# A change to a kernel

A Trainium2 kernel in Tile. Each change is traced through the code before it is run; then its result is given, and at the end why.

## The inputs

The reference program's inputs, by name, type and shape:

~~~text
L0_attn_x: float32 [4, 512, 256]
L0_attn_Wq_down: float32 [256, 48]
L0_attn_q_norm_w: float32 [48]
L0_attn_Wq_up: float32 [48, 2048]
L0_attn_Wq_rope: float32 [256, 1024]
L0_attn_Wkv_down: float32 [256, 64]
L0_attn_kv_norm_w: float32 [64]
L0_attn_Wk_up: float32 [64, 2048]
L0_attn_Wv_up: float32 [64, 2048]
L0_attn_Wk_rope: float32 [256, 1024]
L0_attn_Wout: float32 [2048, 256]
L0_ffn_gate_w: float32 [16, 256]
L0_ffn_W1: float32 [16, 176, 256]
L0_ffn_W2: float32 [16, 256, 176]
L0_ffn_W3: float32 [16, 176, 256]
L0_ffn_Ws1: float32 [352, 256]
L0_ffn_Ws2: float32 [256, 352]
L0_ffn_Ws3: float32 [352, 256]
L0_c: float32 [4, 256]
L0_wmod: float32 [256, 1536]
~~~

## The kernel

This version passes the check below. Parts that the changes do not touch are left out, as marked.

~~~python
from collections import deque
from contextlib import ExitStack
import numpy as np
import concourse.bass as bass
import concourse.tile as tile
from concourse import mybir
from concourse.bass import ts
from concourse.masks import make_identity
from concourse._compat import with_exitstack
F32 = mybir.dt.float32
I32 = mybir.dt.int32
AF = mybir.ActivationFunctionType
ALU = mybir.AluOpType
AX = mybir.AxisListType
PSUM = bass.MemoryType.PSUM
DRAM = bass.MemoryType.DRAM
P = 128
B, S, D = 4, 512, 256
NT = S // P
KD = D // P
H, HD, RD = 16, 128, 64
NPAIR = H // 2
DQ, DKV = 48, 64
E, I = 16, 176
NG, TOPG, TOPK = 4, 2, 4
SH = 2 * I
NB = B * NT
T = B * S
I2 = I - P
NFS = (SH + P - 1) // P
LASTS = SH - (NFS - 1) * P
CAP = T
XS = E * CAP + P
NTILE = (T * TOPK + E * (P - 1)) // P
EARLY = -((E * (P - 1) - (T - S) * TOPK) // P)
ROW = D + 2
NOWHERE = 1 << 20
LN_EPS = 1e-5
# ... lines 39 to 45 stand in the diff
SWAP = [i ^ 1 for i in range(32)]
@with_exitstack
def adaln_block(ctx: ExitStack, tc: tile.TileContext, a: dict):
    nc = tc.nc
    const = ctx.enter_context(tc.tile_pool(name="const", bufs=1))
    ident = const.tile([P, P], F32, name="ident")
    make_identity(nc, ident)
    x = const.tile([P, B * NT, D], F32, name="x")
    gw = const.tile([P, KD, E], F32, name="gw")
    before = const.tile([P, E, E], F32, name="before")
    tri = const.tile([P, P], F32, name="tri")
    ones = const.tile([P, P], F32, name="ones")
    kth = const.tile([P, TOPK, E], F32, name="kth")
    first = const.tile([P, E], F32, name="first")
    number = const.tile([P, 1], F32, name="number")
    dest = const.tile([P, NB, TOPK], I32, name="dest")
    modT = const.tile([P, 4, B], F32, name="modT")
    run = const.tile([P, E], F32, name="run")
    zero = const.tile([1, S], F32, name="zero")
    nc.vector.memset(zero, 0.0)
    half = const.tile([P, 2 * NT], F32, name="half")
    nc.vector.memset(half, -0.5)
    dram = ctx.enter_context(tc.tile_pool(name="dram", bufs=1, space=DRAM))
    xs = dram.tile([XS, ROW], F32, name="xs")
    ys = dram.tile([T * TOPK, D], F32, name="ys")
    modd = dram.tile([B, 4, D], F32, name="modd")
    h2d = dram.tile([B, P, KD, S], F32, name="h2d")
    tabs = [dram.tile([n, 2], I32, name=f"tab{i}") for i, n in enumerate((EARLY, NTILE - EARLY))]
    fill = const.tile([P, ROW], F32, name="fill")
    taken = const.tile([P, E], F32, name="taken")
    psum = ctx.enter_context(tc.tile_pool(name="psum", bufs=2, space=PSUM))
    one = ctx.enter_context(tc.tile_pool(name="one", bufs=1))
    mw0 = ctx.enter_context(tc.tile_pool(name="mw0", bufs=MW[0]))
    x_dram = a["x"].rearrange("b (t p) d -> p (b t) d", p=P)
# ... lines 80 to 109 stand in the diff
            si = s[:, t : t + 2].unsqueeze(3).to_broadcast(shape)
# ... lines 111 to 140 stand in the diff
                nc.tensor.matmul(
# ... lines 142 to 147 stand in the diff
            nc.vector.tensor_scalar(s, s, 1.0, None, ALU.add)
# ... lines 149 to 157 stand in the diff
            ms.rearrange("p t (g e) -> p t g e", g=NG),
# ... lines 159 to 165 stand in the diff
        nc.vector.tensor_copy(upto[:, 0, :], run)
        for t in range(NT):
            nc.vector.tensor_tensor(upto[:, t + 1, :], upto[:, t, :], sel[:, t, :], ALU.add)
        nc.vector.tensor_copy(run, upto[:, NT, :])
        yield
# ... lines 171 to 176 stand in the diff
        )
        nc.vector.tensor_tensor(sel, sel, s, ALU.mult)
        tot = one.tile([P, NT], F32, tag="tot", name=f"tot_{b}")
        nc.vector.tensor_reduce(tot, sel, AX.X, ALU.add)
        rt = one.tile([P, NT], F32, tag="rt", name=f"rt_{b}")
        nc.vector.reciprocal(rt, tot)
# ... lines 183 to 194 stand in the diff
            nc.vector.tensor_tensor(
# ... lines 196 to 226 stand in the diff
        ni = small("ni", E, I32)
        v.tensor_scalar(ni, pn, float(P - 1) if late else 0.0, None, ALU.add)
        v.tensor_scalar(ni, ni, 7, None, ALU.arith_shift_right)
        n = small("n", E)
        v.tensor_copy(n, ni)
        if late:
# ... lines 233 to 238 stand in the diff
        v.tensor_tensor(ends, starts, n, ALU.add)
        done = small("done", E + 1)
        v.memset(done[:, 0:1], 1.0)
# ... lines 242 to 247 stand in the diff
            v.tensor_tensor(starts, starts, taken, ALU.subtract)
        else:
            v.tensor_scalar(taken, starts, -1.0, float(EARLY), ALU.mult, ALU.add)
            v.tensor_scalar(taken, taken, 0.0, None, ALU.max)
            v.tensor_tensor(taken, taken, n, ALU.min)
# ... lines 253 to 258 stand in the diff
        v.tensor_scalar(er[:, 1:2], er[:, 1:2], float(E * CAP), None, ALU.min)
        v.tensor_scalar(er[:, 0:1], er[:, 0:1], float(E - 1), None, ALU.min)
        ei = small("ei", 2, I32)
# ... lines 262 to 269 stand in the diff
        rope = aw.tile([P, 2, S], F32, name="rope")
        wqk = aw.tile([DQ, NPAIR, P], F32, name="wqk")
# ... lines 272 to 297 stand in the diff
            for t, n in ((before, "before"), (tri, "tri"), (ones, "ones"), (kth, "kth"), (first, "first"), (number, "number"), (dest, "dest")):
                nc.sync.dma_start(t, a[n])
            nc.sync.dma_start(fill, a["fill"])
            n = XS // P
# ... lines 302 to 340 stand in the diff
                    nc.tensor.matmul(
                        pq[:, i, :], wq[:, g * NPAIR + i, :], wk[:, g * NPAIR + i, :],
                        start=True, stop=True,
                    )
                nc.vector.tensor_scalar(
# ... lines 346 to 378 stand in the diff
                    nc.tensor.matmul(
# ... lines 380 to 389 stand in the diff
            nc.vector.tensor_scalar(ss[:, 0, :], ss[:, 0, :], 1.0 / DKV, RMS_EPS, ALU.mult, ALU.add)
# ... lines 391 to 420 stand in the diff
                d["qb"][j] = big.tile([P, 2, S], F32, tag="qb", name=f"qb_{b}_{j}")
            w, dst = (wqr, d["qb"][j]) if which == "q" else (wkr, d["kb"][j % 2])
            pp = psum.tile([P, S], F32, tag="proj", name=f"pp{which}_{b}_{j}")
            for k in range(KD):
# ... lines 425 to 447 stand in the diff
                pc, d["qb"][j][:, s, ts(t, P)], d["kb"][j % 2][:, s, :], start=True, stop=True
            )
            nm = tmp.tile([P, 1], F32, tag="nm", name=f"nm_{n}", bufs=4)
            nc.vector.tensor_reduce(nm, pc, AX.X, ALU.max, negate=True)
# ... lines 452 to 461 stand in the diff
            for t in range(NT):
                nc.tensor.transpose(pt[:, ts(t, P)], d["es"][s, t][:, ts(k, P)], ident)
            et = tmp.tile([P, S], F32, tag="et", name=f"et_{b}_{j}_{s}_{k}", bufs=8)
            if vector:
                nc.vector.tensor_copy(et, pt)
            else:
                nc.scalar.copy(et, pt)
            d["et"][s, k] = et
        def values(b, j, ks):
            d = st[b]
            if ks[0] == 0:
                d["cx"] = psum.tile([P, S], F32, tag="proj", name=f"cx_{b}_{j}")
            cx = d["cx"]
            for k in ks:
                for s in range(2):
                    nc.tensor.matmul(
# ... lines 478 to 486 stand in the diff
                d["po"] = [
                    psum.tile([P, 2, D], F32, tag=f"po{t2}", bufs=1, name=f"po_{b}_{t2}")
                    for t2 in range(NT // 2)
                ]
                for po in d["po"]:
                    nc.tensor.matmul(
                        po.rearrange("p t d -> p (t d)"), zero[:, 0:P], zero, start=True, stop=False
                    )
            for t in range(NT):
                nc.tensor.matmul(
# ... lines 497 to 565 stand in the diff
        late = int(i >= EARLY)
        at = i - EARLY * late
        _, (e, r) = nc.values_load_multi_w_load_instructions(
            tabs[late][at : at + 1, :], engines=[mybir.EngineType.SP], min_val=0, max_val=E * CAP,
            skip_runtime_bounds_check_because="both are clamped where they are computed",
        )
        e = nc.s_assert_within(
            e, 0, E - 1, skip_runtime_bounds_check_because="clamped where it is computed"
        )
        pool = mw0 if i % sum(MW) < MW[0] else mw
        we = pool.tile([P, KD * 2 * I + D], F32, tag="we", name=f"we_{i}")
        nc.sync.dma_start(we, a["we"][bass.ds(e, 1)].rearrange("o p n -> p (o n)"))
        wl = pool.tile([I2, D], F32, tag="wl", name=f"wl_{i}")
        nc.sync.dma_start(wl, a["wl"][bass.ds(e, 1)].rearrange("o p n -> p (o n)"))
        xt = pool.tile([P, ROW], F32, tag="xt", name=f"xt_{i}")
        d = nc.sync.dma_start(xt, xs[bass.ds(r, P), :])
        if not late:
            tc.declare_no_dep(d.ins, group="late", reason="the last batch's rows come behind these")
        return xt, we, wl
    def turn(xt, i):
        px = psum.tile([P, KD, P], F32, tag="st", bufs=4, name=f"px_{i}")
        for k in range(KD):
            nc.tensor.transpose(px[:, k, :], xt[:, ts(k, P)], ident)
        xT = mt.tile([P, KD, P], F32, tag="xT", name=f"xT_{i}", bufs=3)
        nc.vector.tensor_copy(xT, px)
        return xT
    def hidden(i, xT, we):
        ph = psum.tile([P, 2 * I], F32, tag="proj", name=f"ph_{i}")
        for k in range(KD):
            nc.tensor.matmul(
                ph, xT[:, k, :], we[:, k * 2 * I : (k + 1) * 2 * I],
                start=(k == 0), stop=(k == KD - 1),
# ... lines 598 to 600 left out
        nc.vector.tensor_tensor(g, g, ph[:, I:], ALU.mult)
        return g
    def back(i, g):
        pg = psum.tile([P, 2, P], F32, tag="st", bufs=4, name=f"pgT_{i}")
        nc.tensor.transpose(pg[:, 0, :], g[:, 0:P], ident)
        nc.tensor.transpose(pg[0:I2, 1, :], g[:, P:], ident)
        gT = mt.tile([P, 2, P], F32, tag="gT", name=f"gT_{i}")
        nc.scalar.copy(gT[:, 0, :], pg[:, 0, :])
        nc.vector.tensor_copy(gT[0:I2, 1, :], pg[0:I2, 1, :])
        return gT
    def output(i, gT, xt, we, wl):
        py = psum.tile([P, D], F32, tag=f"po{i % 2}", bufs=1, name=f"py_{i}")
        nc.tensor.matmul(py, gT[:, 0, :], we[:, KD * 2 * I :], start=True, stop=False)
        nc.tensor.matmul(py, gT[0:I2, 1, :], wl, start=False, stop=True)
        y = mt.tile([P, D], F32, tag="y", name=f"y_{i}", bufs=12)
        nc.scalar.activation(y, py, AF.Copy, scale=xt[:, D : D + 1])
        s = nc.gpsimd.indirect_dma_start(
            out=ys[:, :],
            out_offset=bass.IndirectOffsetOnAxis(ap=xt[:, D + 1 : D + 2].bitcast(I32), axis=0),
            in_=y, in_offset=None, bounds_check=T * TOPK - 1, oob_is_err=False,
        )
        tc.declare_no_dep(s.ins, group="out", reason="each row is written once")
        tc.add_to_no_dep_group("out", s.ins)
    loaded, turned, g = {}, {}, {}
    last = route(B - 1)
    for i in range(-2, NTILE):
        if i + 2 < NTILE:
            loaded[i + 2] = load(i + 2)
            turned[i + 2] = turn(loaded[i + 2][0], i + 2)
        if i >= 0:
            gT = back(i, g.pop(i))
        if 0 <= i + 1 < NTILE:
# ... lines 633 to 644 stand in the diff
    ws2 = mt.tile([P, NFS, D], F32, name="ws2", bufs=1)
    nc.sync.dma_start(ws2[:, 0 : NFS - 1, :], a["ws2"][0 : (NFS - 1) * P, :].rearrange("(f p) d -> p f d", p=P))
    nc.sync.dma_start(ws2[0:LASTS, NFS - 1, :], a["ws2"][(NFS - 1) * P : SH, :])
    gb = mt.tile([P, B, D], F32, name="gb", bufs=1)
    nc.sync.dma_start(gb, modd[:, 3, :].unsqueeze(0).to_broadcast([P, B, D]))
    h2T = {}
    for b in range(B):
        h2T[b] = mt.tile([P, KD, S], F32, name=f"h2_{b}", bufs=1)
        nc.sync.dma_start(h2T[b], h2d[b])
    def combine(t):
        yt = mt.tile([P, TOPK, D], F32, tag="yt", name=f"yt_{t}", bufs=4)
        nc.sync.dma_start(
            yt, ys[t * P * TOPK : (t + 1) * P * TOPK, :].rearrange("(p k) d -> p k d", k=TOPK)
        )
        nc.vector.tensor_tensor(yt[:, 0:2, :], yt[:, 0:2, :], yt[:, 2:4, :], ALU.add)
        nc.gpsimd.tensor_tensor(yt[:, 0, :], yt[:, 0, :], yt[:, 1, :], ALU.add)
        nc.vector.tensor_tensor(yt[:, 0, :], yt[:, 0, :], gb[:, t // NT, :], ALU.mult)
        nc.gpsimd.tensor_tensor(x[:, t, :], x[:, t, :], yt[:, 0, :], ALU.add)
    def shared(b):
        gs = []
        for f in range(NFS):
            m = P if f < NFS - 1 else LASTS
            p = [psum.tile([P, S], F32, tag=("st", "proj")[i], bufs=(4, 2)[i], name=f"ps{i}_{b}_{f}") for i in range(2)]
            for i in range(2):
                for k in range(KD):
                    nc.tensor.matmul(
                        p[i][0:m, :], ws13[:, k, i * SH + f * P : i * SH + f * P + m], h2T[b][:, k, :],
                        start=(k == 0), stop=(k == KD - 1),
                    )
            g = mt.tile([P, S], F32, tag="sg", name=f"sg_{b}_{f}", bufs=6)
            nc.scalar.activation(g[0:m, :], p[0][0:m, :], AF.Silu)
            nc.vector.tensor_tensor(g[0:m, :], g[0:m, :], p[1][0:m, :], ALU.mult)
            gs.append(g)
        for t in range(NT):
            pz = psum.tile([P, D], F32, tag="st", bufs=4, name=f"pz_{b}_{t}")
            for f in range(NFS):
                m = P if f < NFS - 1 else LASTS
                nc.tensor.matmul(
                    pz, gs[f][0:m, ts(t, P)], ws2[0:m, f, :], start=(f == 0), stop=(f == NFS - 1)
                )
            z = mt.tile([P, D], F32, tag="z", name=f"z_{b}_{t}", bufs=4)
            nc.vector.tensor_tensor(z, pz, gb[:, b, :], ALU.mult)
# ... lines 687 to 701 left out
def kernel(**inputs):
# ... lines 703 to 709 left out
    fill = np.zeros((P, ROW), np.float32)
    fill[:, D + 1] = np.full(P, NOWHERE, np.int32).view(np.float32)
    token = np.arange(T, dtype=np.int32).reshape(NB, P).T
    arrays = {
# ... lines 714 to 718 left out
        "kvn": np.tile(v["L0_attn_kv_norm_w"], 2).reshape(P, 1),
# ... lines 720 to 753 left out
~~~

## The check

Each version is built for the chip and then run in the instruction-level simulator with its race detector on. The run must end, and the outputs must be finite and agree with the reference within bounds. A version can fail by a data race, a semaphore race, a deadlock, NaN or inf, wrong values, a read of memory that it has not written, or a refusal by the build. The simulator fills memory that was never written with NaN and refuses most reads of bytes that still belong to an earlier tile. Tile gives a tile its slot at its first write; tiles of one tag take their slots in the order in which the code first writes them, while other ready work may be reordered; a deadlock over slots is found when the kernel is built. The race detector takes semaphore waits and drains, with what follows from them, as order. Queue order serves between TensorE's matmuls and transposes, except in the row-tile case below; on another engine it does not order a compute instruction's write after an earlier compute instruction's read, whatever the distance. It also counts as data races, when nothing orders them, two engines on one PSUM bank and 32-partition quadrant, reads included; two matmuls from different row tiles of one tiling mode into one bank and quadrant; and two Pool instructions in which different Q7 cores both read or both write the same 16 partitions, the cores being counted from each operand's start partition. A wait on an engine's compute instruction covers its earlier compute instructions. Most reads of SBUF or PSUM bytes last written under another tensor's name are refused, padding included.

## Change 1, to the kernel above

~~~diff
--- before.py
+++ after.py
@@ -39,7 +39,9 @@
 RMS_EPS = 1e-6
 FLIPS = {1: ((0, 0), (0, 1), (0, 2)), 2: ((0, 3), (1, 0), (1, 1)), 5: ((1, 2), (1, 3))}
 VALUES = {6: (0, 1), 7: (2, 3)}
-ROUTE_AT = (0, 4, 5, 6, 12)
+SCALED_BY_ACT = (3, 4, 6, 7)
+DOWN_IN, ROUTE_IN = (0, 3), (1, 2, 6, 7)
+ROUTE_STEPS = 2
 MW = (3, 7)
 THETA = 10000.0
 SCALE = (HD + RD) ** -0.5
@@ -80,30 +82,35 @@
     out_dram = a["out"].rearrange("b (t p) d -> p (b t) d", p=P)
     def rsqrt(out, var, n):
         nc.gpsimd.tensor_tensor(out, var, half[:, 0:n], ALU.pow)
-    def norm(pool, b, name, tag):
+    def norm(pool, b, name, tag, out):
         st = pool.tile([P, NT, 6], F32, tag="st", name=f"st_{name}")
         mv = pool.tile([P, NT, 2], F32, tag="mv", name=f"mv_{name}")
         for t in range(NT):
             nc.vector.bn_stats(st[:, t, :], x[:, b * NT + t, :])
             nc.vector.bn_aggr(mv[:, t, :], st[:, t, :])
+            yield
         ve = pool.tile([P, NT], F32, tag="ve", name=f"ve_{name}")
         nc.vector.tensor_scalar(ve, mv[:, :, 1], LN_EPS, None, ALU.add)
         rs = pool.tile([P, NT], F32, tag="rs", name=f"rs_{name}")
         rsqrt(rs, ve, NT)
         xn = pool.tile([P, NT, D], F32, tag=tag, name=f"xn_{name}")
+        out.append(xn)
+        yield
         for t in range(NT):
             nc.vector.tensor_scalar(
                 xn[:, t, :], x[:, b * NT + t, :], mv[:, t, 0:1], rs[:, t : t + 1],
                 ALU.subtract, ALU.mult,
             )
-        return xn
+            if t % 2:
+                yield
     routed = {}
     rows = {}
     def spread(b):
         rows[b] = one.tile([P, 3, D], F32, tag="rows", name=f"rows_{b}", bufs=2)
         nc.sync.dma_start(rows[b], modd[b : b + 1, 0:3, :].to_broadcast([P, 3, D]))
-    def rank(name, s, n):
+    def rank(name, s, n, out):
         r = one.tile([P, NT, n], F32, tag="rk", name=f"rk_{name}")
+        out.append(r)
         for t in range(0, NT, 2):
             shape = [P, 2, n, n]
             sj = s[:, t : t + 2].unsqueeze(2).to_broadcast(shape)
@@ -111,30 +118,39 @@
             gr = one.tile(shape, F32, tag="gr", name=f"gr_{name}_{t}")
             eq = one.tile(shape, F32, tag="eq", name=f"eq_{name}_{t}")
             nc.vector.tensor_tensor(gr, sj, si, ALU.is_gt)
+            if n > NG:
+                yield
             nc.vector.tensor_tensor(eq, sj, si, ALU.is_equal)
+            if n > NG:
+                yield
             nc.vector.tensor_tensor(
                 eq, eq, before[:, 0:n, 0:n].unsqueeze(1).to_broadcast(shape), ALU.mult
             )
+            if n > NG:
+                yield
             nc.vector.tensor_tensor(gr, gr, eq, ALU.add)
+            if n > NG:
+                yield
             nc.vector.tensor_reduce(r[:, t : t + 2], gr, AX.X, ALU.add)
-        return r
+            yield
     def route(b):
-        xn = norm(one, b, f"f{b}", "xnf")
+        xn = []
+        yield from norm(one, b, f"f{b}", "xnf", xn)
+        xn = xn[0]
         h2T = one.tile([P, KD, S], F32, tag="h2T", name=f"h2T_{b}")
-        nc.gpsimd.tensor_tensor(
-            xn, xn, rows[b][:, 2, :].unsqueeze(1).to_broadcast([P, NT, D]), ALU.mult
-        )
         for t in range(NT):
+            nc.gpsimd.tensor_tensor(xn[:, t, :], xn[:, t, :], rows[b][:, 2, :], ALU.mult)
             nc.gpsimd.tensor_tensor(xn[:, t, :], xn[:, t, :], rows[b][:, 1, :], ALU.add)
-        yield
+        for _ in range(3):
+            yield
         for k in range(KD):
             pt = psum.tile([P, S], F32, tag="st", bufs=4, name=f"pf_{b}_{k}")
             for t in range(NT):
                 nc.tensor.transpose(pt[:, ts(t, P)], xn[:, t, ts(k, P)], ident)
+            yield
             nc.vector.tensor_copy(h2T[:, k, :], pt)
-            if k == KD - 1:
-                nc.sync.dma_start(h2d[b], h2T)
-            yield
+        nc.sync.dma_start(h2d[b], h2T)
+        yield
         pg = psum.tile([P, NT, E], F32, tag="st", bufs=4, name=f"pgate_{b}")
         for t in range(NT):
             for k in range(KD):
@@ -142,6 +158,7 @@
                     pg[:, t, :], h2T[:, k, ts(t, P)], gw[:, k, :],
                     start=(k == 0), stop=(k == KD - 1),
                 )
+        yield
         s = one.tile([P, NT, E], F32, tag="s", name=f"s_{b}")
         if b < B - 1:
             nc.scalar.activation(s, pg, AF.Exp, scale=-1.0)
@@ -149,9 +166,12 @@
             nc.vector.reciprocal(s, s)
         else:
             nc.scalar.activation(s, pg, AF.Sigmoid)
+        yield
         gs = one.tile([P, NT, NG], F32, tag="gs", name=f"gs_{b}")
         nc.vector.tensor_reduce(gs, s.rearrange("p t (g e) -> p t g e", g=NG), AX.X, ALU.max)
-        gm = rank(f"g{b}", gs, NG)
+        gm = []
+        yield from rank(f"g{b}", gs, NG, gm)
+        gm = gm[0]
         nc.vector.tensor_scalar(gm, gm, float(TOPG), None, ALU.is_lt)
         ms = one.tile([P, NT, E], F32, tag="ms", name=f"ms_{b}")
         nc.vector.tensor_tensor(
@@ -159,7 +179,9 @@
             s.rearrange("p t (g e) -> p t g e", g=NG),
             gm.unsqueeze(3).to_broadcast([P, NT, NG, E // NG]), ALU.mult,
         )
-        r = rank(f"e{b}", ms, E)
+        r = []
+        yield from rank(f"e{b}", ms, E, r)
+        r = r[0]
         sel = one.tile([P, NT, E], F32, tag="sel", name=f"sel_{b}")
         nc.vector.tensor_scalar(sel, r, float(TOPK), None, ALU.is_lt)
         upto = one.tile([P, NT + 1, E], F32, tag="upto", name=f"upto_{b}")
@@ -171,6 +193,7 @@
         pp = psum.tile([P, NT, E], F32, tag="st", bufs=4, name=f"ppos_{b}")
         nc.tensor.matmul(pp, tri, sel, start=True, stop=False)
         nc.tensor.matmul(pp, ones, upto[:, 0:NT, :], start=False, stop=True)
+        yield
         sv = one.tile([P, NT, 2, E], F32, tag="sv", name=f"sv_{b}")
         nc.vector.tensor_tensor(
             sv[:, :, 0, :], pp, first.unsqueeze(1).to_broadcast([P, NT, E]), ALU.add
@@ -183,12 +206,14 @@
         nc.vector.tensor_tensor(
             sv[:, :, 1, :], sel, rt.unsqueeze(2).to_broadcast([P, NT, E]), ALU.mult
         )
+        yield
         shape = [P, NT, TOPK, E]
         eq = one.tile(shape, F32, tag="eq", name=f"eqk_{b}")
         nc.vector.tensor_tensor(
             eq, r.unsqueeze(2).to_broadcast(shape), kth.unsqueeze(1).to_broadcast(shape),
             ALU.is_equal,
         )
+        yield
         sw = one.tile([P, 2, NT, TOPK], F32, tag="sw", name=f"sw_{b}")
         for i in range(2):
             m = one.tile(shape, F32, tag="gr", name=f"mk_{b}_{i}")
@@ -196,31 +221,35 @@
                 m, eq, sv[:, :, i, :].unsqueeze(2).to_broadcast(shape), ALU.mult
             )
             nc.vector.tensor_reduce(sw[:, i], m, AX.X, ALU.add)
+            yield
         si = one.tile([P, NT, TOPK], I32, tag="si", name=f"si_{b}", bufs=2)
         nc.vector.tensor_copy(si, sw[:, 0])
-        routed[b] = xn, sw, si
-    def dispatch(b, t):
-        xn, sw, si = routed[b]
-        h = one.tile([P, TOPK, ROW], F32, tag="hr", name=f"hr_{b}_{t}", bufs=2)
-        nc.vector.tensor_copy(
-            h[:, :, 0:D], xn[:, t, :].unsqueeze(1).to_broadcast([P, TOPK, D])
-        )
-        nc.vector.tensor_copy(h[:, :, D], sw[:, 1, t, :])
-        nc.vector.tensor_copy(h[:, :, D + 1].bitcast(I32), dest[:, b * NT + t, :])
-        for k in range(TOPK):
-            i = nc.gpsimd.indirect_dma_start(
-                out=xs[:, :],
-                out_offset=bass.IndirectOffsetOnAxis(ap=si[:, t, k : k + 1], axis=0),
-                in_=h[:, k, :], in_offset=None, bounds_check=XS - 1, oob_is_err=False,
+        for t in range(NT):
+            h = one.tile([P, TOPK, ROW], F32, tag="hr", name=f"hr_{b}_{t}", bufs=2)
+            nc.vector.tensor_copy(
+                h[:, :, 0:D], xn[:, t, :].unsqueeze(1).to_broadcast([P, TOPK, D])
             )
-            tc.declare_no_dep(i.ins, group="scatter", reason="each row is written once")
-            tc.add_to_no_dep_group("scatter", i.ins)
-            if b == B - 1:
-                tc.add_to_no_dep_group("late", i.ins)
+            nc.vector.tensor_copy(h[:, :, D], sw[:, 1, t, :])
+            nc.vector.tensor_copy(h[:, :, D + 1].bitcast(I32), dest[:, b * NT + t, :])
+            for k in range(TOPK):
+                i = nc.gpsimd.indirect_dma_start(
+                    out=xs[:, :],
+                    out_offset=bass.IndirectOffsetOnAxis(ap=si[:, t, k : k + 1], axis=0),
+                    in_=h[:, k, :], in_offset=None, bounds_check=XS - 1, oob_is_err=False,
+                )
+                tc.declare_no_dep(i.ins, group="scatter", reason="each row is written once")
+                tc.add_to_no_dep_group("scatter", i.ins)
+                if b == B - 1:
+                    tc.add_to_no_dep_group("late", i.ins)
+            for _ in range(3):
+                yield
+        if b >= B - 2:
+            yield from schedule(b - B + 2)
     def schedule(late):
         n_tiles = NTILE - EARLY if late else EARLY
         pn = psum.tile([P, E], F32, tag="st", bufs=4, name=f"pn_{late}")
         nc.tensor.matmul(pn, ones, run, start=True, stop=True)
+        yield
         def small(name, w, dt=F32):
             return one.tile([P, w], dt, tag=f"sch_{name}", name=f"{name}_{late}")
         v = nc.vector
@@ -233,6 +262,7 @@
             v.tensor_tensor(n, n, taken, ALU.subtract)
         m = one.tile([P, E, E], F32, tag="gr", name=f"m_{late}")
         v.tensor_tensor(m, before, n.unsqueeze(1).to_broadcast([P, E, E]), ALU.mult)
+        yield
         starts = small("starts", E)
         v.tensor_reduce(starts, m, AX.X, ALU.add)
         ends = small("ends", E)
@@ -242,6 +272,7 @@
         v.tensor_scalar(done[:, 1:], ends, number, None, ALU.is_le)
         er = small("er", 2)
         v.tensor_reduce(er[:, 0:1], done[:, 1:], AX.X, ALU.add)
+        yield
         its = small("its", E)
         v.tensor_tensor(its, done[:, 0:E], done[:, 1:], ALU.subtract)
         if late:
@@ -253,6 +284,7 @@
         v.tensor_tensor(its, its, starts, ALU.mult)
         past = small("past", 1)
         v.tensor_reduce(past, its, AX.X, ALU.add)
+        yield
         v.tensor_tensor(past, number, past, ALU.subtract)
         v.tensor_scalar(past, past, float(P), None, ALU.mult)
         v.scalar_tensor_tensor(er[:, 1:2], er[:, 0:1], float(CAP), past, ALU.mult, ALU.add)
@@ -262,8 +294,13 @@
         v.tensor_copy(ei, er)
         nc.sync.dma_start(tabs[late], ei[0:n_tiles, :])
     order = ExitStack()
+    order.enter_context(
+        tc.manual_schedule(engines={getattr(mybir.EngineType, e) for e in ("PE", "DVE", "Activation", "SP")})
+    )
     with ExitStack() as actx:
         aw = actx.enter_context(tc.tile_pool(name="aw", bufs=1))
+        big = actx.enter_context(tc.tile_pool(name="big", bufs=2))
+        tmp = actx.enter_context(tc.tile_pool(name="tmp", bufs=2))
         wdown = aw.tile([P, KD, DKV + DQ], F32, name="wdown")
         wqr = aw.tile([P, KD, H * RD], F32, name="wqr")
         wkr = aw.tile([P, KD, H * RD], F32, name="wkr")
@@ -272,26 +309,36 @@
         wvo = aw.tile([P, NPAIR, D], F32, name="wvo")
         qn = aw.tile([DQ, 1], F32, name="qn")
         kvn = aw.tile([P, 1], F32, name="kvn")
-        with tc.tile_pool(name="setup", bufs=1) as sp:
-            cT = sp.tile([P, KD, B], F32, name="cT")
-            wmod = sp.tile([P, KD, 6 * D], F32, name="wmod")
-            wq = sp.tile([P, H, DQ], F32, name="wq")
-            wk = sp.tile([P, H, DKV], F32, name="wk")
-            wv = sp.tile([P, H, DKV], F32, name="wv")
-            wo = sp.tile([P, H, D], F32, name="wo")
-            nc.sync.dma_start(cT, a["cT"].rearrange("(k p) b -> p k b", p=P))
-            nc.sync.dma_start(x[:, 0:NT, :], x_dram[:, 0:NT, :])
-            nc.scalar.dma_start(wmod, a["wmod"].rearrange("(k p) n -> p k n", p=P))
-            nc.sync.dma_start(wdown, a["wdown"].rearrange("(k p) n -> p k n", p=P))
-            nc.sync.dma_start(qn, a["qn"])
-            nc.sync.dma_start(kvn, a["kvn"])
-            nc.scalar.dma_start(wq, a["wqT"].rearrange("(h p) r -> p h r", p=P))
-            nc.scalar.dma_start(wk, a["wkT"].rearrange("(h p) r -> p h r", p=P))
-            nc.sync.dma_start(wqr, a["wqr"].rearrange("(k p) n -> p k n", p=P))
-            nc.sync.dma_start(wkr, a["wkr"].rearrange("(k p) n -> p k n", p=P))
-            nc.sync.dma_start(rope, a["rope"])
-            nc.scalar.dma_start(wv, a["wvT"].rearrange("(h p) r -> p h r", p=P))
-            nc.scalar.dma_start(wo, a["wo"].rearrange("(h p) d -> p h d", p=P))
+        cT = aw.tile([P, KD, B], F32, name="cT")
+        sc = aw.tile([P, KD, B], F32, name="sc")
+        wm = a["wmod"].rearrange("(k p) n -> p k n", p=P)
+        wmod = [one.tile([P, KD, 2 * D], F32, tag="xnf", name="wmod0")]
+        wq = one.tile([P, H, DQ], F32, tag="h2T", name="wq")
+        wk = big.tile([P, H, DKV], F32, tag="qb", name="wk")
+        wv = [tmp.tile([P, H // 2, DKV], F32, tag="e", name=f"wv{i}", bufs=12) for i in range(2)]
+        wo = [tmp.tile([P, 2, D], F32, tag="et", name=f"wo{i}", bufs=8) for i in range(NPAIR)]
+        nc.sync.dma_start(cT, a["cT"].rearrange("(k p) b -> p k b", p=P))
+        nc.sync.dma_start(x[:, 0:NT, :], x_dram[:, 0:NT, :])
+        nc.sync.dma_start(wmod[0], wm[:, :, 0 : 2 * D])
+        nc.sync.dma_start(wdown, a["wdown"].rearrange("(k p) n -> p k n", p=P))
+        nc.sync.dma_start(kvn, a["kvn"])
+        nc.sync.dma_start(qn, a["qn"])
+        nc.sync.dma_start(wqr, a["wqr"].rearrange("(k p) n -> p k n", p=P))
+        nc.sync.dma_start(wq, a["wqT"].rearrange("(h p) r -> p h r", p=P))
+        nc.sync.dma_start(wk, a["wkT"].rearrange("(h p) r -> p h r", p=P))
+        nc.sync.dma_start(rope, a["rope"])
+        nc.sync.dma_start(wkr, a["wkr"].rearrange("(k p) n -> p k n", p=P))
+        wvT = a["wvT"].rearrange("(h p) r -> p h r", p=P)
+        woT = a["wo"].rearrange("(h p) d -> p h d", p=P)
+        for i in range(2):
+            nc.sync.dma_start(wv[i], wvT[:, ts(i, H // 2), :])
+        for i in range(NPAIR):
+            nc.sync.dma_start(wo[i], woT[:, ts(i, 2), :])
+        nc.vector.memset(run, 0.0)
+        def rest():
+            for i in range(2):
+                wmod.append(big.tile([P, KD, 2 * D], F32, tag=f"kb{i}", name=f"wmod{i + 1}"))
+                nc.sync.dma_start(wmod[-1], wm[:, :, (2 + 2 * i) * D : (4 + 2 * i) * D])
             for b in range(1, B):
                 nc.sync.dma_start(x[:, ts(b, NT), :], x_dram[:, ts(b, NT), :])
             nc.sync.dma_start(gw, a["gw"].rearrange("(k p) n -> p k n", p=P))
@@ -302,39 +349,19 @@
             xsv = xs.rearrange("(p n) c -> p n c", p=P)
             for i in range(0, n, 32):
                 m = min(32, n - i)
-                nc.sync.dma_start(xsv[:, i : i + m, :], fill.unsqueeze(1).to_broadcast([P, m, ROW]))
-            nc.vector.memset(run, 0.0)
-            sc = sp.tile([P, KD, B], F32, name="sc")
+                nc.gpsimd.dma_start(xsv[:, i : i + m, :], fill.unsqueeze(1).to_broadcast([P, m, ROW]))
+        def modulate():
             nc.scalar.activation(sc, cT, AF.Silu)
             pm = psum.tile([P, 4, B], F32, tag="st", bufs=4, name="pm")
             for m in range(4):
                 for k in range(KD):
                     nc.tensor.matmul(
-                        pm[:, m, :], wmod[:, k, ts(m, P)], sc[:, k, :],
+                        pm[:, m, :], wmod[0][:, k, ts(m, P)], sc[:, k, :],
                         start=(k == 0), stop=(k == KD - 1),
                     )
             nc.vector.tensor_copy(modT, pm)
             nc.vector.tensor_scalar(modT[:, 2:4, :], modT[:, 2:4, :], 1.0, None, ALU.add)
-            def gate_floor(g, sign):
-                nc.vector.tensor_scalar(sign, g, 0.0, 2.0, ALU.is_ge, ALU.mult)
-                nc.vector.tensor_scalar(sign, sign, -1.0, None, ALU.add)
-                nc.vector.tensor_tensor(g, g, sign, ALU.mult)
-                nc.vector.scalar_tensor_tensor(g, g, 0.25, sign, ALU.max, ALU.mult)
-            mod = sp.tile([B, 4, D], F32, name="mod")
-            for i in range(2):
-                pg = psum.tile([B, 2, D], F32, tag="proj", name=f"pg_{i}")
-                for k in range(KD):
-                    nc.tensor.matmul(
-                        pg.rearrange("b i d -> b (i d)"), sc[:, k, :],
-                        wmod[:, k, (2 + 2 * i) * D : (4 + 2 * i) * D],
-                        start=(k == 0), stop=(k == KD - 1),
-                    )
-                nc.vector.tensor_copy(mod[:, 2 * i : 2 * i + 2, :], pg)
-            nc.vector.tensor_scalar(mod[:, 2], mod[:, 2], 1.0, None, ALU.add)
-            for i in (0, 3):
-                sgn = sp.tile([B, D], F32, tag="sgn", name=f"sgn_{i}")
-                gate_floor(mod[:, i], sgn)
-            nc.sync.dma_start(modd, mod)
+        def absorb():
             for g in range(2):
                 pq = psum.tile([DQ, NPAIR, DKV], F32, tag="st", bufs=4, name=f"pwqk_{g}")
                 for i in range(NPAIR):
@@ -346,33 +373,56 @@
                     wqk[:, ts(g, NPAIR // 2), :].rearrange("p j (i r) -> p (j i) r", i=2),
                     pq, qn, SCALE, ALU.mult, ALU.mult,
                 )
-            nc.gpsimd.tensor_scalar(wqr, wqr, SCALE, None, ALU.mult)
+        def gates():
             for g in range(NPAIR // 2):
-                pv = psum.tile([P, 2, D], F32, tag="proj", name=f"pwvo_{g}")
+                pv = psum.tile([P, 2, D], F32, tag="st", bufs=4, name=f"pwvo_{g}")
                 for i in range(2):
                     for s in range(2):
                         h = 4 * g + 2 * i + s
                         nc.tensor.matmul(
-                            pv[s * 64 : (s + 1) * 64, i, :], wv[:, h, :], wo[:, h, :],
-                            start=True, stop=True,
+                            pv[s * 64 : (s + 1) * 64, i, :], wv[h // NPAIR][:, h % NPAIR, :],
+                            wo[h // 2][:, h % 2, :], start=True, stop=True,
                         )
+                yield
                 nc.vector.tensor_scalar(wvo[:, ts(g, 2), :], pv, kvn, None, ALU.mult)
-        big = actx.enter_context(tc.tile_pool(name="big", bufs=2))
-        tmp = actx.enter_context(tc.tile_pool(name="tmp", bufs=2))
+            mod = one.tile([B, 4, D], F32, tag="h2T", name="mod")
+            for i in range(2):
+                pg = psum.tile([B, 2, D], F32, tag="st", bufs=4, name=f"pg_{i}")
+                for k in range(KD):
+                    nc.tensor.matmul(
+                        pg.rearrange("b i d -> b (i d)"), sc[:, k, :], wmod[1 + i][:, k, :],
+                        start=(k == 0), stop=(k == KD - 1),
+                    )
+                yield
+                nc.vector.tensor_copy(mod[:, 2 * i : 2 * i + 2, :], pg)
+            nc.vector.tensor_scalar(mod[:, 2], mod[:, 2], 1.0, None, ALU.add)
+            for i in (0, 3):
+                yield
+                g = mod[:, i]
+                sign = tmp.tile([B, D], F32, tag="sign", name=f"sign_{i}", bufs=1)
+                nc.vector.tensor_scalar(sign, g, 0.0, 2.0, ALU.is_ge, ALU.mult)
+                nc.vector.tensor_scalar(sign, sign, -1.0, None, ALU.add)
+                nc.vector.tensor_tensor(g, g, sign, ALU.mult)
+                nc.vector.scalar_tensor_tensor(g, g, 0.25, sign, ALU.max, ALU.mult)
+            nc.sync.dma_start(modd, mod)
         st = {}
         def down(b):
             hT = big.tile([P, KD, S], F32, tag="hT", name=f"hT_{b}")
-            xn = norm(one, b, f"a{b}", "xna")
-            yield
+            kb = [big.tile([P, 2, S], F32, tag=f"kb{i}", name=f"kb{i}_{b}") for i in range(2)]
+            d = st[b] = dict(hT=hT, kb=kb, qb={}, e={}, et={}, ctxT={})
+            xn = []
+            yield from norm(one, b, f"a{b}", "xna", xn)
+            xn = xn[0]
             for k in range(KD):
                 pt = psum.tile([P, S], F32, tag="st", bufs=4, name=f"pt_{b}_{k}")
                 for t in range(NT):
                     nc.tensor.transpose(pt[:, ts(t, P)], xn[:, t, ts(k, P)], ident)
+                yield
                 nc.vector.tensor_scalar(
                     hT[:, k, :], pt, modT[:, 2 + k, b : b + 1], modT[:, k, b : b + 1],
                     ALU.mult, ALU.add,
                 )
-                yield
+            yield
             pd = psum.tile([P, NT, DKV + DQ], F32, tag="st", bufs=4, name=f"pd_{b}")
             for t in range(NT):
                 for k in range(KD):
@@ -380,10 +430,12 @@
                         pd[:, t, :], hT[:, k, ts(t, P)], wdown[:, k, :],
                         start=(k == 0), stop=(k == KD - 1),
                     )
+            yield
             cr = one.tile([P, NT, DKV + DQ], F32, tag="cr", name=f"cr_{b}")
             nc.scalar.copy(cr, pd)
             sq = one.tile([P, NT, DKV + DQ], F32, tag="sq", name=f"sq_{b}")
             nc.vector.tensor_tensor(sq, cr, cr, ALU.mult)
+            yield
             ss = one.tile([P, 2, NT], F32, tag="ss", name=f"ss_{b}")
             nc.vector.tensor_reduce(ss[:, 0, :], sq[:, :, 0:DKV], AX.X, ALU.add)
             nc.vector.tensor_reduce(ss[:, 1, :], sq[:, :, DKV:], AX.X, ALU.add)
@@ -391,30 +443,32 @@
             nc.vector.tensor_scalar(ss[:, 1, :], ss[:, 1, :], 1.0 / DQ, RMS_EPS, ALU.mult, ALU.add)
             rr = one.tile([P, 2, NT], F32, tag="rr", name=f"rr_{b}")
             rsqrt(rr.rearrange("p c t -> p (c t)"), ss.rearrange("p c t -> p (c t)"), 2 * NT)
-            ckv = big.tile([P, NT, 2, DKV], F32, tag="ckv", name=f"ckv_{b}")
+            yield
+            ckv = d["ckv"] = big.tile([P, NT, 2, DKV], F32, tag="ckv", name=f"ckv_{b}")
             rk = rr[:, 0, :].unsqueeze(2).to_broadcast([P, NT, DKV])
             for i in range(2):
                 nc.vector.tensor_tensor(ckv[:, :, i, :], cr[:, :, 0:DKV], rk, ALU.mult)
+            yield
+            pk = psum.tile([P, S], F32, tag="st", bufs=4, name=f"pk_{b}")
+            for t in range(NT):
+                nc.tensor.transpose(pk[:, ts(t, P)], ckv[:, t].rearrange("p i r -> p (i r)"), ident)
             cq = one.tile([P, NT, DQ], F32, tag="cq", name=f"cq_{b}")
             nc.vector.tensor_tensor(
                 cq, cr[:, :, DKV:], rr[:, 1, :].unsqueeze(2).to_broadcast([P, NT, DQ]), ALU.mult
             )
             yield
-            pk = psum.tile([P, S], F32, tag="st", bufs=4, name=f"pk_{b}")
-            for t in range(NT):
-                nc.tensor.transpose(pk[:, ts(t, P)], ckv[:, t].rearrange("p i r -> p (i r)"), ident)
-            kb = [big.tile([P, 2, S], F32, tag=f"kb{i}", name=f"kb{i}_{b}") for i in range(2)]
-            for i in range(2):
-                for s in range(2):
-                    r = slice(s * 64, s * 64 + 64)
-                    nc.vector.tensor_scalar(kb[i][r, s, :], pk[r, :], kvn[r, :], None, ALU.mult)
-            yield
             pc = psum.tile([DQ, S], F32, tag="st", bufs=4, name=f"pc_{b}")
             for t in range(NT):
                 nc.tensor.transpose(pc[:, ts(t, P)], cq[:, t, :], ident)
-            cqT = big.tile([DQ, S], F32, tag="cqT", name=f"cqT_{b}")
+            for s in range(2):
+                r = slice(s * 64, s * 64 + 64)
+                nc.vector.tensor_scalar(kb[0][r, s, :], pk[r, :], kvn[r, :], None, ALU.mult)
+            yield
+            for s in range(2):
+                r = slice(s * 64, s * 64 + 64)
+                nc.scalar.activation(kb[1][r, s, :], pk[r, :], AF.Copy, scale=kvn[r, :])
+            cqT = d["cqT"] = big.tile([DQ, S], F32, tag="cqT", name=f"cqT_{b}")
             nc.scalar.copy(cqT, pc)
-            st[b] = dict(hT=hT, ckv=ckv, kb=kb, cqT=cqT, qb={}, e={}, et={}, ctxT={})
         def turned(b, j, which):
             d = st[b]
             if which == "q":
@@ -425,23 +479,28 @@
                 nc.tensor.matmul(
                     pp, w[:, k, ts(j, P)], d["hT"][:, k, :], start=(k == 0), stop=(k == KD - 1)
                 )
-            t1 = tmp.tile([P, S], F32, tag="t1", name=f"t1{which}_{b}_{j}")
-            t2 = tmp.tile([P, S], F32, tag="t2", name=f"t2{which}_{b}_{j}", bufs=1)
-            nc.vector.tensor_tensor(t1, pp, rope[:, 0, :], ALU.mult)
-            nc.vector.tensor_tensor(t2, pp, rope[:, 1, :], ALU.mult)
-            t3 = tmp.tile([P, S], F32, tag="t3", name=f"t3{which}_{b}_{j}", bufs=1)
-            nc.vector.stream_shuffle(t3, t2, SWAP)
-            nc.gpsimd.tensor_tensor(dst[0:64, 1, :], t1[0:64, :], t3[0:64, :], ALU.add)
-            nc.gpsimd.tensor_tensor(dst[64:128, 0, :], t1[64:128, :], t3[64:128, :], ALU.add)
+            def after():
+                t1 = tmp.tile([P, S], F32, tag="t1", name=f"t1{which}_{b}_{j}")
+                t2 = tmp.tile([P, S], F32, tag="t2", name=f"t2{which}_{b}_{j}", bufs=1)
+                nc.vector.tensor_tensor(t2, pp, rope[:, 1, :], ALU.mult)
+                t3 = tmp.tile([P, S], F32, tag="t3", name=f"t3{which}_{b}_{j}", bufs=1)
+                nc.vector.tensor_tensor(t1, pp, rope[:, 0, :], ALU.mult)
+                nc.vector.stream_shuffle(t3, t2, SWAP)
+                nc.gpsimd.tensor_tensor(dst[0:64, 1, :], t1[0:64, :], t3[0:64, :], ALU.add)
+                nc.gpsimd.tensor_tensor(dst[64:128, 0, :], t1[64:128, :], t3[64:128, :], ALU.add)
+            return after
         def absorbed(b, j):
             d = st[b]
             qb = d["qb"][j]
             pa = psum.tile([P, S], F32, tag="proj", name=f"pa_{b}_{j}")
             nc.tensor.matmul(pa, wqk[:, j, :], d["cqT"], start=True, stop=True)
-            nc.scalar.copy(qb[0:64, 0, :], pa[0:64, :])
-            nc.scalar.copy(qb[64:128, 1, :], pa[64:128, :])
-        def scores(b, j, s, t):
+            def after():
+                nc.scalar.copy(qb[0:64, 0, :], pa[0:64, :])
+                nc.scalar.copy(qb[64:128, 1, :], pa[64:128, :])
+            return after
+        def scores(b, j, slot):
             d = st[b]
+            s, t = divmod(slot, NT)
             n = f"{b}_{j}_{s}_{t}"
             pc = psum.tile([P, S], F32, tag="st", bufs=4, name=f"psc_{n}")
             nc.tensor.matmul(
@@ -452,10 +511,15 @@
             e = tmp.tile([P, S], F32, tag="e", name=f"e_{n}", bufs=12)
             den = tmp.tile([P, 1], F32, tag="den", name=f"den_{n}", bufs=4)
             nc.scalar.activation(e, pc, AF.Exp, bias=nm, accum_out=den)
-            rd = tmp.tile([P, 1], F32, tag="rd", name=f"rd_{n}", bufs=4)
-            nc.vector.reciprocal(rd, den)
-            nc.vector.tensor_scalar(e, e, rd, None, ALU.mult)
             d["e"][s, t] = e
+            def after():
+                rd = tmp.tile([P, 1], F32, tag="rd", name=f"rd_{n}", bufs=4)
+                nc.vector.reciprocal(rd, den)
+                if slot in SCALED_BY_ACT:
+                    nc.scalar.activation(e, e, AF.Copy, scale=rd)
+                else:
+                    nc.vector.tensor_scalar(e, e, rd, None, ALU.mult)
+            return after
         def flip(b, j, s, k, vector=False):
             d = st[b]
             pt = psum.tile([P, S], F32, tag="st", bufs=4, name=f"ptr_{b}_{j}_{s}_{k}")
@@ -478,9 +542,11 @@
                         cx[s * 64 : s * 64 + 64, :], d["ckv"][:, k, 0, :], d["et"][s, k],
                         start=(k == 0), stop=(k == NT - 1),
                     )
-            if ks[-1] == NT - 1:
-                d["ctxT"][j] = big.tile([P, S], F32, tag="ctxT", name=f"ctxT_{b}_{j}")
-                nc.vector.tensor_copy(d["ctxT"][j], cx)
+            def after():
+                if ks[-1] == NT - 1:
+                    d["ctxT"][j] = big.tile([P, S], F32, tag="ctxT", name=f"ctxT_{b}_{j}")
+                    nc.scalar.copy(d["ctxT"][j], cx)
+            return after
         def project(b, j):
             d = st[b]
             if j == 0:
@@ -497,69 +563,94 @@
                     d["po"][t // 2][:, t % 2, :], d["ctxT"][j][:, ts(t, P)], wvo[:, j, :],
                     start=False, stop=(j == NPAIR - 1 and t % 2 == 1),
                 )
-            if j == NPAIR - 1:
-                for t2 in range(NT // 2):
-                    o = one.tile([P, 2, D], F32, tag="o", name=f"o_{b}_{t2}", bufs=2)
-                    nc.vector.tensor_tensor(
-                        o, d["po"][t2], rows[b][:, 0, :].unsqueeze(1).to_broadcast([P, 2, D]), ALU.mult
-                    )
-                    xs = x[:, b * NT + 2 * t2 : b * NT + 2 * t2 + 2, :]
-                    nc.gpsimd.tensor_tensor(xs, xs, o, ALU.add)
-        def extra(b, j, slot):
-            if (j, slot) == (6, 0):
-                spread(b)
-            if b > 0:
-                if (j, slot) == (1, 1):
-                    steps["route"] = route(b - 1)
-                if (j, slot) in ((1, 1), (2, 1), (2, 2), (3, 1), (4, 1)):
-                    next(steps["route"], None)
-                if (j, slot) == (5, 1) and b == B - 1:
-                    schedule(0)
-                for t, at in enumerate(((5, 0), (5, 7), (6, 1), (6, 7))):
-                    if at == (j, slot):
-                        dispatch(b - 1, t)
-            if b + 1 < B:
-                if (j, slot) == (1, 2):
-                    steps["down"] = down(b + 1)
-                if slot == 2 and 1 <= j <= 6:
-                    next(steps["down"], None)
-        steps = {}
-        for _ in down(0):
+            def after():
+                if j == NPAIR - 1:
+                    for t2 in range(NT // 2):
+                        o = one.tile([P, 2, D], F32, tag="o", name=f"o_{b}_{t2}", bufs=2)
+                        nc.vector.tensor_tensor(
+                            o, d["po"][t2], rows[b][:, 0, :].unsqueeze(1).to_broadcast([P, 2, D]), ALU.mult
+                        )
+                        xs = x[:, b * NT + 2 * t2 : b * NT + 2 * t2 + 2, :]
+                        nc.gpsimd.tensor_tensor(xs, xs, o, ALU.add)
+            return after
+        steps = {"down": deque(), "route": deque()}
+        def step(kind):
+            q = steps[kind]
+            while q:
+                try:
+                    next(q[0])
+                    return
+                except StopIteration:
+                    q.popleft()
+        def step_all(kind):
+            while steps[kind]:
+                step(kind)
+        first_down = down(0)
+        for _ in range(7):
+            next(first_down)
+        modulate()
+        nc.gpsimd.tensor_scalar(wqr, wqr, SCALE, None, ALU.mult)
+        for _ in range(4):
+            next(first_down)
+        turned(0, 0, "q")()
+        absorb()
+        turned_k = turned(0, 0, "k")
+        for _ in first_down:
             pass
-        turned(0, 0, "q")
-        turned(0, 0, "k")
-        absorbed(0, 0)
+        turned_k()
+        absorbed(0, 0)()
+        rest()
+        steps["route"].append(gates())
         pairs = [(b, j) for b in range(B) for j in range(NPAIR)]
+        then_do = []
         for g, (b, j) in enumerate(pairs):
             prev = pairs[g - 1] if g else None
             then = pairs[g + 1] if g + 1 < len(pairs) else None
             for slot in range(2 * NT):
-                scores(b, j, slot // NT, slot % NT)
+                if (j, slot) == (0, 0) and b + 1 < B:
+                    steps["down"].append(down(b + 1))
+                if (j, slot) == (1, 1) and b:
+                    steps["route"].append(route(b - 1))
+                if (j, slot) == (6, 0):
+                    spread(b)
+                todo, then_do = then_do, [scores(b, j, slot)]
+                for f in todo:
+                    f()
                 if slot == 0 and g > 1:
-                    project(*pairs[g - 2])
+                    then_do.append(project(*pairs[g - 2]))
                 if prev is not None:
                     for s, k in FLIPS.get(slot, ()):
                         flip(*prev, s, k)
                     if slot in VALUES:
-                        values(*prev, VALUES[slot])
+                        then_do.append(values(*prev, VALUES[slot]))
                 if then is not None:
                     if slot == 3:
-                        turned(*then, "q")
+                        then_do.append(turned(*then, "q"))
                     if slot == 4:
-                        turned(*then, "k")
+                        then_do.append(turned(*then, "k"))
                     if slot == 5:
-                        absorbed(*then)
-                extra(b, j, slot)
+                        then_do.append(absorbed(*then))
+                if g == 0:
+                    step("route")
+                elif slot in DOWN_IN or j == 0:
+                    step("down" if steps["down"] else "route")
+                elif slot in ROUTE_IN:
+                    step("route")
+            if j == NPAIR - 2:
+                step_all("down")
             st[b]["es"] = st[b].pop("e")
             st[b]["e"] = {}
         prev = pairs[-1]
-        project(*pairs[-2])
+        for f in then_do:
+            f()
+        step_all("route")
+        project(*pairs[-2])()
         for k in range(NT):
             for s in range(2):
                 flip(*prev, s, k, s == 1)
             if k % 2:
-                values(*prev, (k - 1, k))
-        project(*prev)
+                values(*prev, (k - 1, k))()
+        project(*prev)()
     mw = ctx.enter_context(tc.tile_pool(name="mw", bufs=MW[1]))
     mt = ctx.enter_context(tc.tile_pool(name="mt", bufs=2))
     def load(i):
@@ -633,12 +724,9 @@
             g[i + 1] = hidden(i + 1, turned.pop(i + 1), loaded[i + 1][1])
         if i >= 0:
             output(i, gT, *loaded.pop(i))
-        if i in ROUTE_AT:
-            next(last, None)
-        if i - ROUTE_AT[-1] in (1, 3, 5, 7):
-            dispatch(B - 1, (i - ROUTE_AT[-1]) // 2)
-        if i == ROUTE_AT[-1] + 1:
-            schedule(1)
+        if i >= 0:
+            for _ in range(ROUTE_STEPS):
+                next(last, None)
     order.close()
     ws13 = mt.tile([P, KD, 2 * SH], F32, name="ws13", bufs=1)
     nc.sync.dma_start(ws13, a["ws13"].rearrange("(k p) n -> p k n", p=P))
~~~

### Trace

1. Hunks in order.
   - Constants: `ROUTE_AT` goes; `DOWN_IN`, `ROUTE_IN`, `ROUTE_STEPS` and `SCALED_BY_ACT` come.
   - `norm`, `rank`, `route` become finer generators. Tags st/mv/ve/rs, xnf, rk, gr, eq and h2T are touched, and PSUM tag "st" is held over yields.
   - `dispatch` and `schedule` are folded into `route`.
   - `manual_schedule` fixes the order of PE, DVE, Activation and SP.
   - The setup pool goes; its weights borrow xnf, h2T, qb, kb0/kb1, e and et. The xs fill moves to Pool.
   - `gates` and `down` become stepped generators.
   - `turned`, `absorbed`, `scores`, `values` and `project` return a deferred `after`.
   - The main loop and the expert loop get new stepping.

2. Space, in bytes per partition during attention.
   - const: ident 512, x 16384, gw 128, before 1024, tri and ones 1024, kth 256, first 64, number 32, dest 256, modT 64, run 64, zero 2048, half 32, fill 1056, taken 64: 23008.
   - one: norm smalls 192, xnf and xna 8192, rows 6144, rk 256, gr and eq 4096, h2T 4096, s/gs/ms/sel/upto/tot/rt 1216, sv/sw/si 768, hr 8256, cr and sq 3584, ss/rr 64, cq 768, o 4096, schedule smalls 512: 42240.
   - mw0: 3 x (3840 + 1024 + 1056) = 17760.
   - aw: 896 + 8192 + 8192 + 4096 + 4096 + 8192 + 128 = 33792.
   - big: 8192 + 16384 + 8192 + 3 x 4096 = 45056.
   - tmp: t1 to t3 8192, nm/den/rd 384, e 24576, et 16384, sign 1024: 50560.
   - The sum is 212416. The Trainium skill's SBUF page gives about 208 KiB usable, about 212,800 bytes. It fits by about 400 bytes, which is thin; any hidden constant would have to stay under that. PSUM is 4 + 2 + 1 + 1 = 8 banks.

3. Borrowed slots. Does any borrower outlive the room?
   - `wk` takes one qb slot and qb_0_0 the other. qb_0_1 is first written after slot 3 of pair 0, while `wk` is last read in `absorb()` before the loop.
   - The `wo` tiles fill all 8 et slots. Their last reads are gates steps 1 to 4 in pair 0; the first `flip` is in pair 1. Two `wv` plus eight e tiles make 10 of 12.
   - kb0 holds kb0_0 and wmod1. kb0_1 is first written in `down(1)`, which is not stepped while `if g == 0: step("route")` holds. wmod1 and wmod2 are read at gates steps 5 and 6, in pair 0, so a slot comes back while kb0_0 lives. This needs slots from a free pool, which is how Tile allocates.
   - h2T passes from wq to mod to h2T_0. The modd DMA is emitted at the ninth gates step, pair 1 slot 1, before `spread(0)` at (0,6) reads modd.

4. Prologue order. Seven `next` calls end `norm` (4 + 1 + 2 yields). `modulate()` writes modT, and only the ninth `next` reads it into hT. The eleventh leaves pd computed, so hT is whole before `turned(0, 0, "q")`. `wqr` is scaled before that too. `absorb` fills wqk before `absorbed`, and cqT exists once `for _ in first_down` ends. Every read has a writer.

5. Deferred evacuation and tag "proj" (2 bufs). The q projection is written in slot 3 and evacuated in slot 4; k in 4 and 5; pa in 5 and 6; cx in 6 and 7, evacuated at the next slot 0. Each `todo` runs before the next projection matmul, so at most two are live. ctxT for pair g-2 is set in `todo` of slot 0 before `project(*pairs[g - 2])`. The e tile of slot 7 is scaled at slot 0, ahead of the flips in slot 1. e reaches 12 at slot 3, and slot 4 finds the four of s=0, whose flips ended in slot 2.

6. Tag "st" (4 bufs) under a fixed PE order: can held tiles block it? `down` holds at most two across a yield (pk and pc), `route` or `gates` one. One bank stays free, and scores and flips each drain theirs in the same call. A sequential run in code order never lacks a bank. In the expert loop only one route tile is held beside px and pgT.

7. Do two generators' `norm` share st/mv/ve/rs (1 buf) while interleaved? `down(b+1)` has 16 yields. For b of 1 and 2, the whole pair j=0 gives it 8, ending its norm at the seventh, and `route(b-1)` is only appended at (1,1). In b=0 there is no route beside it. In b=3 there is no down. No overlap, hence no slot cycle.

8. Route counts. A route has 45 yields: 7 norm, 3, 2, 1, 1, 1, then ranks 2 + 10, then 1, 1, 1, 1, 2, then 12.
   - b=1 gives 28 steps plus 5 freed by down's end: route(0) reaches 33.
   - b=2 gives 33: 12 finish route(0), 21 go to route(1).
   - b=3 gives 8 + 42 = 50: 24 for route(1), 26 for route(2). `step_all("route")` ends route(2) and runs `schedule(0)`.
   - rows_3 at (3,6) needs rows_1 back; route(1) read it at step 8, in b=2. x of batch b is updated in `todo` at (1,1) slot 1, before route's first step at that slot's end.

9. Does `step_all("down")` finish down in time? It runs at the end of j=6, and `turned(*then)` for the next batch comes in j=7. The kb rotary halves and the kvn halves are disjoint, and `kb[1]` by ACT is read no earlier than j=1. ACT and DVE both read pk in one bank; Tile serialises a same-bank pair.

10. Expert loop. NTILE = 79, EARLY = 33. `load(33)` comes at i=31, after 31 x 2 = 62 steps. Route(3) plus schedule needs 49 yields and a last `next`, 50, met at i=24, so tabs[1] is written before it is read. Early loads have no dependency on late scatters only, and the scatters of batches 0 to 2 still order them. run includes exactly those batches at `schedule(0)`.

11. Pool and operands. The fill's `nc.gpsimd.dma_start` writes xs as a plain SBUF to DRAM copy, with the scatters tracked after it. The per-t multiply by `rows[b][:, 2, :]` equals the old broadcast. Pool has no PSUM operand. Activation with `scale=rd` or `kvn[r, :]` is a per-partition scale. No operand stands out as illegal.

12. Weighing: no certain fault was found. The riskiest new reuse is kb0_1 beside wmod1 and kb0_0, closed by `gates()` being stepped through pair 0 before `down(1)` starts. Remaining risks are the margin of about 400 bytes and a slot cycle under the fixed order. A pass is forecast, with a build-time deadlock as the main alternative.

Verdict before the run: it passes the check (chance of passing: 72 in 100).

### Result

The version passed the check.

## Why change 1 passed

A near version deadlocked:

~~~text
DeadlockException: Deadlock detected!
Tile et_0_0_0_0_475 (needed by I-476, InstTensorCopy from kernel.py::532) is waiting for a slot of tag 'et' of pool 'tmp' (bufs=8); all of that tag's slots are held by wo0_123, wo1_124, wo2_125, wo3_126, wo4_127, wo5_128, wo6_129, wo7_130.
Tile pwvo_0_491 (needed by I-492, InstMatmult from kernel.py::382) is waiting for a slot of tag 'st' of pool 'psum' (bufs=4); all of that tag's slots are held by pt_1_1_455, ptr_0_0_0_0_470, ptr_0_0_0_1_477, ptr_0_0_0_2_484.
If the tiles on a line above must be live at the same time, raise bufs= for their tag or give some of them another tag.
  line 836, in kernel: with tile.TileContext(nc) as tc:
~~~

From that version to this one:

~~~diff
--- before.py
+++ after.py
@@ -631,5 +631,7 @@
                     if slot == 5:
                         then_do.append(absorbed(*then))
-                if slot in DOWN_IN or j == 0:
+                if g == 0:
+                    step("route")
+                elif slot in DOWN_IN or j == 0:
                     step("down" if steps["down"] else "route")
                 elif slot in ROUTE_IN:
~~~

The easiest place to break is the reuse of the eight et slots. `wo = [tmp.tile([P, 2, D], F32, tag="et", name=f"wo{i}", bufs=8) for i in range(NPAIR)]` fills all of them, and only the matmuls in `gates()` release them. The lines `if g == 0:` / `step("route")` spend pair 0's eight slots on `gates()`. Its first four steps, which read every `wo` tile, come in slots 0 to 3. The first `flip` comes at slot 1 of pair 1.

The near version lacked that branch, so in pair 0 `step("down" if steps["down"] else "route")` advanced `down(1)`. Seven steps ended its norm, the eighth made pt_1_0, and the ninth, at slot 0 of pair 1, made pt_1_1. Slot 1 then issued three flips before the first gates step.

The message shows the rest. et_0_0_0_0 waits on wo0 to wo7; pwvo_0 waits on pt_1_1 and the three ptr tiles. The ptr copies need an et slot, which only gates matmuls behind them free; those matmuls in turn lack an st slot. pt_1_1's copy would free one, but it belongs to the tenth step of `down(1)`, at slot 3 of pair 1. In DVE order it stands behind the gates step of slot 2, which reads pwvo_0. The rule that decides it, slots held until their readers are done, is shown by the message. The near version gave no program.

On a chip. No chip run of this version is shown, and a pass in the simulator leaves that open.

The trace in hindsight. The forecast was right. Step 3 decided it: all eight et slots hold `wo`, last read in gates steps 1 to 4 of pair 0, before the first `flip`. Step 12 ranks kb0_1 as the riskiest reuse, yet cites the stepping that also protects et; the near run broke at et. Step 8 has a slip: "x of batch b is updated" should be batch b-1, since at pair (b,1) slot 0 projects (b-1,7). Recounted and right: 212416 bytes with about 400 spare, 45 route yields, 16 down yields, 79 and 33 tiles, 50 steps met at i=24. The pass settles the doubts about the margin and a slot cycle.

To carry over. When setup weights borrow the slots of a loop's tag under a manual schedule, count the generator steps to each borrower's last read. Check that this read is issued before the first loop tile of that tag that finds no other slot free.
